# Regrouping the TensorE slots of the two adjacency passes into pairs that share one load group

A Trainium2 kernel in raw Bass, reviewed for correctness before it was run.

## The reference

~~~python
import numpy as np
import jax
import jax.numpy as jnp
def _softmax(x, axis=-1):
    return jax.nn.softmax(x, axis=axis)
def _gelu(x):
    return jax.nn.gelu(x, approximate=True)
def _silu(x):
    return jax.nn.silu(x)
def _sigmoid(x):
    return jax.nn.sigmoid(x)
def _layernorm(x, axis=-1, eps=1e-05):
    m = jnp.mean(x, axis=axis, keepdims=True)
    v = jnp.var(x, axis=axis, keepdims=True)
    return (x - m) / jnp.sqrt(v + eps)
def _scatter_add(tgt, idx, src, axis=0):
    return tgt.at[idx].add(src)
def _segment_sum(src, seg, n):
    return jax.ops.segment_sum(src, seg, n)
kernel_name = 'mk_adj_resnorm_d4_adj_r2_9ef2d0'
def setup_inputs(seed: int=0):
    np.random.seed(seed)
    _w = jnp.asarray
    def _rec_inputs():
        import jax
        import jax.numpy as jnp
        _gk = jax.random.key(seed)
        x = 0.0001732 + 1 * jax.random.normal(jax.random.fold_in(_gk, 1), (5120, 64), jnp.float32)
        _a = jax.random.bernoulli(jax.random.fold_in(_gk, 2), 0.003125, (5120, 5120))
        _af = _a.astype(jnp.float32)
        _af = _af * jax.random.uniform(jax.random.fold_in(_gk, 3), (5120, 5120), jnp.float32, 0.05, 0.02)
        adj = _af
        return (x, adj)
    x, adj = _rec_inputs()
    def _L0_gnn_setup():
        import jax, jax.numpy as jnp
        import numpy as np
        N_USERS = 2048
        N_ITEMS = 3072
        EMB = 64
        LN_EPS = 1e-05
        key = jax.random.key(seed)
        ks = jax.random.split(key, 10)
        N = N_USERS + N_ITEMS
        ego = jax.random.normal(ks[0], (N, EMB), jnp.float32)
        adj = (jax.random.uniform(ks[1], (N, N), jnp.float32) < 0.01).astype(jnp.float32) * 0.02
        xav = float(np.sqrt(6.0 / (EMB + EMB)))
        W_u = jax.random.uniform(ks[2], (EMB, EMB), jnp.float32, -xav, xav)
        W_i = jax.random.uniform(ks[3], (EMB, EMB), jnp.float32, -xav, xav)
        diag_u = jax.random.uniform(ks[4], (N_USERS,), jnp.float32, 0.99, 1.01)
        diag_i = jax.random.uniform(ks[5], (N_ITEMS,), jnp.float32, 0.99, 1.01)
        par_u = jax.random.uniform(ks[6], (2,), jnp.float32, 0.0, 0.99)
        par_i = jax.random.uniform(ks[7], (2,), jnp.float32, 0.0, 0.99)
        ln_gamma = jnp.ones((EMB,), jnp.float32)
        ln_beta = jnp.zeros((EMB,), jnp.float32)
        return {'ego_embeddings': ego, 'adj': adj, 'W_u': W_u, 'diag_u': diag_u, 'par_u': par_u, 'W_i': W_i, 'diag_i': diag_i, 'par_i': par_i, 'ln_gamma': ln_gamma, 'ln_beta': ln_beta}
    _L0_gnn_all = _L0_gnn_setup()
    _L0_gnn_in = {k: v for k, v in _L0_gnn_all.items() if k in ('W_u', 'diag_u', 'par_u', 'W_i', 'diag_i', 'par_i', 'ln_gamma', 'ln_beta')}
    del _L0_gnn_all
    def _L1_gnn_setup():
        import jax, jax.numpy as jnp
        import numpy as np
        N = 8192
        F_IN = 64
        F_OUT = 64
        key = jax.random.key(seed)
        k1, k2, k3 = jax.random.split(key, 3)
        x = jax.random.normal(k1, (N, F_IN), dtype=jnp.float32)
        adj = jax.random.randint(k2, (N, N), 0, 2).astype(jnp.float32)
        W = jax.random.normal(k3, (F_IN, F_OUT), dtype=jnp.float32) * (1.0 / np.sqrt(F_IN))
        b = jnp.zeros((F_OUT,), dtype=jnp.float32)
        return {'x': x, 'adj': adj, 'W': W, 'b': b}
    _L1_gnn_all = _L1_gnn_setup()
    _L1_gnn_in = {k: v for k, v in _L1_gnn_all.items() if k in ('W', 'b')}
    del _L1_gnn_all
    def _L2_gnn_setup():
        import jax, jax.numpy as jnp
        import numpy as np
        N = 5000
        DIM = 64
        F_CONST = 1.0
        B_CONST = 0.1
        R_CONST = 0.01
        key = jax.random.key(seed)
        k1, k2 = jax.random.split(key)
        t = jnp.zeros((1,), dtype=jnp.float32)
        x = jax.random.uniform(k1, (N, DIM), dtype=jnp.float32)
        A = jax.random.uniform(k2, (N, N), dtype=jnp.float32)
        return {'t': t, 'x': x, 'A': A}
    _L2_gnn_all = _L2_gnn_setup()
    _L2_gnn_in = {k: v for k, v in _L2_gnn_all.items() if k in ('t',)}
    del _L2_gnn_all
    def _L3_gnn_setup():
        import jax, jax.numpy as jnp
        import numpy as np
        N, D_IN, D_OUT = (4096, 64, 64)
        MAX_NEIGH = 100
        DECAY = 0.5
        key = jax.random.key(seed)
        k1, k2, k3, k4 = jax.random.split(key, 4)
        stdv = 1.0 / np.sqrt(D_OUT)
        inputs = {'input': jax.random.normal(k1, (N, D_IN), dtype=jnp.float32), 'adj': jax.random.randint(k2, (N, N), 0, 2).astype(jnp.float32), 'weight': jax.random.uniform(k3, (D_IN, D_OUT), minval=-stdv, maxval=stdv, dtype=jnp.float32), 'bias': jax.random.uniform(k4, (D_OUT,), minval=-stdv, maxval=stdv, dtype=jnp.float32)}
        return inputs
    _L3_gnn_all = _L3_gnn_setup()
    _L3_gnn_in = {k: v for k, v in _L3_gnn_all.items() if k in ('weight', 'bias')}
    del _L3_gnn_all
    return {'x': x, 'adj': adj, 'L0_gnn_W_u': _L0_gnn_in['W_u'], 'L0_gnn_diag_u': _L0_gnn_in['diag_u'], 'L0_gnn_par_u': _L0_gnn_in['par_u'], 'L0_gnn_W_i': _L0_gnn_in['W_i'], 'L0_gnn_diag_i': _L0_gnn_in['diag_i'], 'L0_gnn_par_i': _L0_gnn_in['par_i'], 'L0_gnn_ln_gamma': _L0_gnn_in['ln_gamma'], 'L0_gnn_ln_beta': _L0_gnn_in['ln_beta'], 'L1_gnn_W': _L1_gnn_in['W'], 'L1_gnn_b': _L1_gnn_in['b'], 'L2_gnn_t': _L2_gnn_in['t'], 'L3_gnn_weight': _L3_gnn_in['weight'], 'L3_gnn_bias': _L3_gnn_in['bias']}
def reference(x, adj, L0_gnn_W_u, L0_gnn_diag_u, L0_gnn_par_u, L0_gnn_W_i, L0_gnn_diag_i, L0_gnn_par_i, L0_gnn_ln_gamma, L0_gnn_ln_beta, L1_gnn_W, L1_gnn_b, L2_gnn_t, L3_gnn_weight, L3_gnn_bias):
    import jax
    import jax.numpy as jnp
    def _L0_gnn_ref(ego_embeddings, adj, W_u, diag_u, par_u, W_i, diag_i, par_i, ln_gamma, ln_beta):
        import jax, jax.numpy as jnp
        import numpy as np
        N_USERS = 2048
        N_ITEMS = 3072
        EMB = 64
        LN_EPS = 1e-05
        nu = diag_u.shape[0]
        res = ego_embeddings
        ego_u = ego_embeddings[:nu]
        ego_i = ego_embeddings[nu:]
        u = par_u[0] * par_u[1] * (diag_u[:, None] * ego_u @ W_u) + ego_u
        i = par_i[0] * par_i[1] * (diag_i[:, None] * ego_i @ W_i) + ego_i
        e = jnp.concatenate([u, i], axis=0)
        h = adj @ (adj.T @ e)
        mu = jnp.mean(h, axis=-1, keepdims=True)
        var = jnp.var(h, axis=-1, keepdims=True)
        out = (h - mu) * jax.lax.rsqrt(var + LN_EPS) * ln_gamma + ln_beta + res
        return out
    def _L1_gnn_ref(x, adj, W, b):
        import jax, jax.numpy as jnp
        import numpy as np
        N = 8192
        F_IN = 64
        F_OUT = 64
        deg = adj.sum(axis=0) + 1.0
        dinv = jnp.where(deg > 0, jax.lax.rsqrt(deg), 0.0)
        xw = x @ W
        z = dinv[:, None] * xw
        out = dinv[:, None] * (adj.T @ z + z) + b
        return jax.nn.relu(out)
    def _L2_gnn_ref(t, x, A):
        import jax, jax.numpy as jnp
        import numpy as np
        N = 5000
        DIM = 64
        F_CONST = 1.0
        B_CONST = 0.1
        R_CONST = 0.01
        Ax = A @ x
        outer = R_CONST * jnp.sum(x * Ax, axis=1, keepdims=True)
        return F_CONST - B_CONST * x - outer
    def _L3_gnn_ref(input, adj, weight, bias):
        import jax, jax.numpy as jnp
        import numpy as np
        N, D_IN, D_OUT = (4096, 64, 64)
        MAX_NEIGH = 100
        DECAY = 0.5
        support = input @ weight
        mask = (adj != 0).astype(support.dtype)
        rank = jnp.cumsum(mask, axis=1)
        deg = rank[:, -1:]
        k = jnp.minimum(deg, float(MAX_NEIGH))
        pos = rank - (deg - k)
        w = mask * jnp.where(pos > 0, DECAY ** (k - pos), 0.0)
        out = w @ support + bias
        return out
    x = _layernorm(x + _L0_gnn_ref(x, adj, L0_gnn_W_u, L0_gnn_diag_u, L0_gnn_par_u, L0_gnn_W_i, L0_gnn_diag_i, L0_gnn_par_i, L0_gnn_ln_gamma, L0_gnn_ln_beta), axis=-1)
    x = _layernorm(x + _L1_gnn_ref(x, adj, L1_gnn_W, L1_gnn_b), axis=-1)
    x = _layernorm(x + _L2_gnn_ref(L2_gnn_t, x, adj), axis=-1)
    x = _layernorm(x + _L3_gnn_ref(x, adj, L3_gnn_weight, L3_gnn_bias), axis=-1)
    return x
_drawn_inputs = setup_inputs
def setup_inputs(seed=0):
    import zlib
    import numpy as np
    out = dict(_drawn_inputs(seed))
    spreads = {'L0_gnn_ln_gamma': (1.0, 0.2), 'L0_gnn_ln_beta': (0.0, 0.1), 'L1_gnn_b': (0.0, 0.1)}
    factors = {'L0_gnn_diag_u': 8.0, 'L0_gnn_W_i': 5.56, 'L0_gnn_diag_i': 8.0}
    for name, (base, spread) in spreads.items():
        noise = np.random.default_rng([zlib.crc32(name.encode()), seed]).standard_normal(out[name].shape)
        drawn = base * np.exp(spread * noise) if base else spread * noise
        out[name] = jnp.asarray(drawn.astype(out[name].dtype))
    for name, factor in factors.items():
        out[name] = (out[name] * factor).astype(out[name].dtype)
    return out
~~~

## The kernel before

This version passed the check below.

Parts that the change does not touch are left out, as marked.

~~~python
from contextlib import ExitStack
import concourse.bass as bass
from concourse import mybir
P = 128
F32 = mybir.dt.float32
F32R = mybir.dt.float32r
BF16 = mybir.dt.bfloat16
I16 = mybir.dt.int16
FP8 = mybir.dt.float8e4
U8 = mybir.dt.uint8
ALU = mybir.AluOpType
ACT = mybir.ActivationFunctionType
AX_X = mybir.AxisListType.X
BANK = 512
LN_EPS = 1e-5
F_CONST, B_CONST, R_CONST = 1.0, 0.1, 0.01
MAX_NEIGH = 100
STEP = 128.0
W_UNIT = 2.0 ** (127 - MAX_NEIGH)
def resnorm_kernel(nc, x, adj, W_u, diag_u, par_u, W_i, diag_i, par_i, gamma, beta, W1, b1, W3, b3, out):
    N, F = x.shape
    K = N // P
    JP = 2
    PW = JP * P
    NP = N // PW
    KU = diag_u.shape[0] // P
    GK = 4
    NG = K // GK
    NS = K // 2
    BACK = 4
    SQRT_SLOT = 8
    NB = 5
    KB = K // NB
    RW = KB * P
    MS = RW // PW
    assert N == NB * 2 * BANK and NS == 2 * NB * JP and NP % 2 == 0 and NP >= 4 and 2 * F == P
    x_d = x.rearrange("(k p) f -> p k f", p=P)
    out_d = out.rearrange("(k p) f -> p k f", p=P)
    adj_d = adj.rearrange("(k p) c -> p k c", p=P)
    mask_d = nc.dram_tensor("mask_t", [NP, NB, P, JP * RW], U8, kind="Internal").ap()
    ctx = ExitStack()
    with ctx:
        def sb(name, shape, dt=F32):
            return ctx.enter_context(nc.sbuf_tensor(name, shape, dt))
        def sem(name):
            return ctx.enter_context(nc.semaphore(name))
# ... lines 47 to 49 left out
        at = [sb(f"at{i}", [P, JP, N]) for i in range(2)]
        nat = sb("nat", [P, K, PW])
        mask = nat[:, :, :].rearrange("p k c -> p (k c)").bitcast(FP8).rearrange("p (j r) -> p j r", j=K)
        hT = sb("hT", [P, NB * BANK])
        mstage = [hT[:, m * BANK:(m + 1) * BANK].bitcast(FP8) for m in range(NB)]
# ... lines 55 to 57 left out
        cy, cc = junk[:, 0:JP, :], junk[:, JP:2 * JP, :]
        tT = sb("tT", [P, PW])
        tv = [sb(f"tv{i}", [P, JP, F]) for i in range(2)]
        s2 = sb("s2", [P, K, 2 * F], F32R)
# ... lines 62 to 77 left out
        hacc = ctx.enter_context(nc.psum_tensor("hacc", [P, NB * BANK], F32))
        tacc = ctx.enter_context(nc.psum_tensor("tacc", [P, BANK], F32))
        turn = [ctx.enter_context(nc.psum_tensor(f"turn{i}", [P, BANK], F32)) for i in range(2)]
# ... lines 81 to 85 left out
        consts = sem("consts")
        nat_in = [sem(f"nat_in{i}") for i in range(NG)]
        mask_in = [sem(f"mask_in{i}") for i in range(NB)]
        mask_out = [sem(f"mask_out{i}") for i in range(NB)]
        out_done = sem("out_done")
        nat_used = [sem(f"nat_used{s}") for s in range(2)]
        tr_done = [sem(f"tr_done{s}") for s in range(2)]
        at_ready = [sem(f"at_ready{s}") for s in range(2)]
        tT_ready = [sem(f"tT_ready{s}") for s in range(2)]
        back_done = [sem(f"back_done{s}") for s in range(2)]
        tv_ready = [sem(f"tv_ready{s}") for s in range(2)]
        back_read = [tv_ready[0], sem("back_read1")]
        mask_made = sem("mask_made")
        u_ready = sem("u_ready")
# ... lines 100 to 132 left out
        FINISH, FSTEPS, FROOT = 4, 8, 5
        LEAD = 2 * KB
        (T_TURN, T_PRODUCT, T_OUTER, T_MEAN, T_CENTER, T_VAR, T_ROOT, T_INVERSE, T_END, T_XT, T_XT_OUT,
         T_XW, T_HIGH, T_LOW) = -1, 0, 1, 3, 4, 6, 7, 8, 10, 11, 12, 13, 14, 15
        def due(n, d):
            i, off = divmod(n + LEAD - d, KB)
            return [i] if off == 0 and 0 <= i < NB else []
        def bank_of(b):
            return hacc[:, b * BANK:(b + 1) * BANK]
        pw3 = [tacc, bank_of(0)]
        def order(s):
            return list(range(NB)) if s == 0 else list(range(NB - 1, -1, -1))
        block = ctx.enter_context(nc.Block())
        def wait_alone(eng, semaphore, value):
# ... lines 147 to 149 left out
        def _(sp):
# ... lines 151 to 167 left out
            def load(column, grp):
                sp.dma_start(nat[:, GK * grp:GK * (grp + 1), :],
                             adj_d[:, GK * grp:GK * (grp + 1), bass.ds(column, PW)]).then_inc(nat_in[grp], 16)
            def store_mask(p, m):
                sp.dma_start(mask_d[bass.ds(p, 1), m, :, :].rearrange("a p c -> p (a c)"),
# ... lines 173 to 182 left out
            with sp.Fori(0, NP - 1) as p:
                for m in range(NB):
                    wait_alone(sp, mask_made, p * NB + m + 1)
                    store_mask(p, m)
                    for grp in (2 * m, 2 * m + 1):
                        load_group(0, p, grp, (p + 1) * PW)
            for m in range(NB):
                sp.wait_ge(mask_made, (NP - 1) * NB + m + 1)
                store_mask(NP - 1, m)
            for grp in range(NG):
                load_group(1, 0, grp, (NP - 2) * PW)
            with sp.Fori(1, NP - 1) as p:
                for grp in range(NG):
                    load_group(1, p, grp, (p - 1) * PW)
            def load_mask(r, q):
                lo = NP - 4 * (q + 1)
# ... lines 199 to 207 left out
                    wait_alone(sp, w_used, (r - 1) * K + 8 * (q + 1))
                    load_mask(r, q)
            with sp.Fori(0, NB) as r:
                wait_alone(sp, y_ready, 2 * r + 2)
                sp.dma_start(out_d[:, bass.ds(r * KB, KB), :], xa[:, bass.ds(r * KB, KB), :]).then_inc(out_done, 16)
            sp.wait_ge(out_done, 16 * NB)
        @block.gpsimd
        def _(pool):
            pool.memset(W2[:, :, :], 0.0).then_inc(made_zero, 1)
            pool.memset(ident[:, :], 0.0).then_inc(consts, 1)
            pool.memset(center[:, :], -1.0 / F).then_inc(consts, 1)
            pool.memset(upto[:, :], -STEP).then_inc(consts, 1)
            pool.memset(rest[:, :], -STEP).then_inc(consts, 1)
            pool.wait_ge(consts, 4)
            pool.affine_select(out=ident[:, :], in_=ident[:, :], compare_op=ALU.not_equal, fill=1.0,
                               base=0, pattern=[[-1, P]], channel_multiplier=1).then_inc(consts, 1)
            pool.affine_select(out=upto[:, :], in_=upto[:, :], compare_op=ALU.is_ge, fill=0.0,
                               base=0, pattern=[[-1, P]], channel_multiplier=1).then_inc(consts, 1)
            pool.affine_select(out=rest[:, :], in_=rest[:, :], compare_op=ALU.is_ge, fill=0.0,
                               base=0, pattern=[[1, P]], channel_multiplier=-1).then_inc(consts, 1)
            pool.wait_ge(consts, 7)
            pool.memset(center[0:F, F:P], 0.0).then_inc(consts, 1)
            pool.memset(center[F:P, 0:F], 0.0).then_inc(consts, 1)
            pool.wait_ge(consts, 9)
            pool.affine_select(out=center[:, :], in_=center[:, :], compare_op=ALU.not_equal, fill=1.0 - 1.0 / F,
                               base=0, pattern=[[-1, P]], channel_multiplier=1).then_inc(consts, 1)
            pool.affine_select(out=upto[:, :], in_=upto[:, :], compare_op=ALU.not_equal, fill=STEP * MAX_NEIGH,
                               base=0, pattern=[[-1, P]], channel_multiplier=1).then_inc(consts, 1)
            pool.affine_select(out=rest[:, :], in_=rest[:, :], compare_op=ALU.not_equal,
                               fill=-STEP * (MAX_NEIGH + 1),
                               base=0, pattern=[[-1, P]], channel_multiplier=1).then_inc(consts, 1)
            for b in range(NB):
                pool.wait_ge(in_x[b], 16)
            pool.wait_ge(in_late, 16 * 8)
            pool.tensor_scalar(xb[:, :, :], xa[:, :, :], 2.0, None, ALU.mult).then_inc(u_ready, 1)
            pool.wait_ge(u_ready, 1)
            pool.tensor_tensor(xb[:, :, :], xb[:, :, :],
                               rows[:, 1, :].rearrange("p (a f) -> p a f", a=1).broadcast_to([P, K, F]),
                               ALU.add).then_inc(u_ready, 1)
            for n in range(-LEAD, K):
                for i in due(n, T_OUTER):
                    b, w = order(1)[i], hg[i % 2][:, :, :]
                    pool.wait_ge(outer_ready, i + 1)
                    outer = sm[:, 6, b * KB:(b + 1) * KB].rearrange("p (n a) -> p n a", a=1).broadcast_to([P, KB, F])
                    pool.tensor_tensor(w, xb[:, b * KB:(b + 1) * KB, :], outer, ALU.subtract).then_inc(less_outer, 1)
                for i in due(n, T_CENTER):
                    w = hg[i % 2][:, :, :]
                    pool.wait_ge(cen_ready, NB + i + 1)
                    if i:
                        pool.wait_ge(var_ready, NVARS0 + NP + i)
                    pool.tensor_tensor(junk[:, :, :], w, w, ALU.mult).then_inc(sq3_ready, 1)
            pool.wait_ge(xt_done[2], NB)
            pool.tensor_tensor(xb[:, :, :], xb[:, :, :],
                               rows[:, 3, :].rearrange("p (a f) -> p a f", a=1).broadcast_to([P, K, F]),
                               ALU.add).then_inc(xb3_ready, 1)
        @block.tensor
        def _(pe):
            mm = nc.tensor.matmul
            def turned(dst, src):
                return mm(dst, src, ident[0:src.shape[0], 0:src.shape[0]], start=True, stop=True, is_transpose=True)
            def turn_x(n, i, b, src, dst):
                pe.wait_ge(*((in_x[b], 16) if n == 0 else (x_ready[n], i + 1)))
                for q in range(KB // 2):
                    k = b * KB + 2 * q
                    last = turned(dst[:, q * P:(q + 1) * P], src[:, k:k + 2, :].rearrange("p k f -> p (k f)"))
                last.then_inc(xt_done[n], 1)
            def project_x(n, i, dst, weight):
                pe.wait_ge(xT_ready[n], i + 1)
                for q in range(KB // 2):
                    last = mm(dst[:, q * P:(q + 1) * P], xT[i % 2][:, q, :],
                              W2[:, weight, :], start=True, stop=True)
                last.then_inc(xw_done[n], 1)
            def first_product(s, p, k):
                h = k % 2
                return mm(tacc[h * F:(h + 1) * F, 0:PW], ez[:, k, :], nat[:, k, :],
                          start=(k < 2), stop=(k >= K - 2), skip_group_check=True)
            def second_product(s, which, n, first, last_panel=False):
                c, j = n // JP, n % JP
                for h in range(2):
                    last = mm(hacc[h * F:(h + 1) * F, c * BANK:(c + 1) * BANK], tv[which][:, j, :],
                              at[which][:, j, (2 * c + h) * BANK:(2 * c + h + 1) * BANK],
                              start=(first and j == 0), stop=(last_panel and j == JP - 1), skip_group_check=True)
                return last
            def buf(s, par_):
                return par_ if s == 0 else 1 - par_
            def back(s, p, par_):
                pe.wait_ge(tT_ready[s], p)
                for j in range(JP):
                    last = turned(turn[(par_ + BACK) % 2][:, j * P:(j + 1) * P], tT[:, j * P:(j + 1) * P])
                last.then_inc(back_done[s], 1)
            def slot(s, p, par_, q, first, transposes, second_first, second=True):
                idx = q + (q >= BACK)
                if q == BACK and not first:
                    if transposes:
                        pe.wait_ge(at_ready[s], p * NS + BACK - 2 + 1)
                    back(s, p, par_)
                if q % 2 == 0:
                    pe.wait_ge(nat_in[q // 2], 16 * (p + 1) if s == 0 else 16 * (p + NP))
                if transposes:
                    if idx == BACK + 2 and not first:
                        pe.wait_ge(back_read[s], p)
                    elif idx == BACK + 2:
                        pe.wait_ge(at_ready[s], BACK - 2 + 1)
                    elif not (first and q < 2):
                        prev = p * NS + (q - 2 if q < BACK or q > BACK + 1 else q - 1)
                        pe.wait_ge(at_ready[s], prev + 1)
                    bank = turn[(par_ + idx) % 2]
                    for kk in range(2):
                        for j in range(JP):
                            last = turned(bank[:, j * PW + kk * P:j * PW + (kk + 1) * P],
                                          nat[:, 2 * q + kk, j * P:(j + 1) * P])
                    last.then_inc(tr_done[s], 1)
                if first and q % (KB // 2) == 0:
                    pe.wait_ge(v_ready[s], q // (KB // 2) + 1)
                if q == 0 and not first:
                    pe.wait_ge(tT_ready[s], p)
                for kk in range(2):
                    last = first_product(s, p, 2 * q + kk)
                if q % 2 == 1:
                    last.then_inc(nat_used[s], 1)
                if second and not first:
                    each = 1 if transposes else 2
                    start = NS - NB * JP // each
                    if q == start:
                        pe.wait_ge(tv_ready[s], p)
                    if q >= start:
                        for n in range(each * (q - start), each * (q - start + 1)):
                            second_product(s, (buf(s, par_) + 1) % 2, n, second_first)
            def panel(s, p, par_, transposes=True, second_first=False, second=True):
                for q in range(NS):
                    slot(s, p, par_, q, False, transposes, second_first, second)
            def panels(s):
                panel(s, 1, 1, s == 0, True)
                if s == 1:
                    pe.sem_inc(tr_done[s], 2 * NS)
                with pe.Fori(1, NP // 2 - 1) as h:
                    panel(s, 2 * h, 0)
                    panel(s, 2 * h + 1, 1)
                panel(s, NP - 2, 0)
                panel(s, NP - 1, 1, second=False)
                pe.wait_ge(at_ready[s], NP * NS)
                back(s, NP, 0)
                banks, early = order(s), (2, 3)[s]
                def bank_adds(p, c, last_panel):
                    for j in range(JP):
                        last = second_product(s, buf(s, p % 2), c * JP + j, False, last_panel)
                    return last
                pe.wait_ge(tv_ready[s], NP - 1)
                for c in banks[:early]:
                    bank_adds(NP - 2, c, False)
                pe.wait_ge(tv_ready[s], NP)
                for i, c in enumerate(banks):
                    if i >= early:
                        bank_adds(NP - 2, c, False)
                    bank_adds(NP - 1, c, True).then_inc(bank_done[s], 1)
                    if i in (1, 2):
                        turn_group(s, i - 1)
            def turn_group(s, i):
                c = order(s)[i]
                if s == 0 and i == 0:
                    pe.wait_ge(centerg_ready, 1)
                pe.wait_ge(hT_ready[s], i + 1)
                if i >= 2:
                    pe.wait_ge(*((sq_ready, max(2 * (i - 2), 1)) if s == 0 else (h_read, i - 1)))
                for q in range(4):
                    src = hT[:, c * BANK + q * P:c * BANK + (q + 1) * P]
                    dst = turn[i % 2][:, q * P:(q + 1) * P]
                    last = mm(dst, src, center[:, :], start=True, stop=True) if s == 0 else turned(dst, src)
                last.then_inc(h_back[s], 1)
                if s == 0:
                    for q in range(4):
                        last = mm(hacc[:, c * BANK + q * P:c * BANK + (q + 1) * P],
                                  hT[:, c * BANK + q * P:c * BANK + (q + 1) * P], centerg[:, :], start=True, stop=True)
                    last.then_inc(hg_back, 1)
            pe.wait_ge(consts, 12)
            turn_x(0, 0, 0, xa, bank_of(0))
            for b in range(NB):
                if b + 1 < NB:
                    turn_x(0, b + 1, b + 1, xa, bank_of(b + 1))
                users = b * KB < KU
                pe.wait_ge(in_Wu if users else in_Wi, 16 * 2)
                project_x(0, b, bank_of(b), 0 if users else 1)
                if b == 0:
                    pe.wait_ge(in_factors, 16 * 4)
                    turned(tacc[:, 0:K], dg[:, :]).then_inc(dg_done, 1)
            for q in range(NS):
                slot(0, 0, 0, q, True, True, False)
            panels(0)
            for b in range(NB):
                if b + 2 < NB:
                    turn_group(0, b + 2)
                ready = [(b - 1) * KB // 2 + q for q in range(KB // 2)] if b else []
                for q in ready[:2]:
                    slot(1, 0, 0, q, True, False, False)
                turn_x(1, b, b, xb, bank_of(b))
                for q in ready[2:]:
                    slot(1, 0, 0, q, True, False, False)
                pe.wait_ge(in_late, 16 * 8)
                project_x(1, b, bank_of(b), 2)
            for q in range((NB - 1) * KB // 2, NS):
                slot(1, 0, 0, q, True, False, False)
            panels(1)
            def weigh(r, n):
                for c in range(2):
                    pe.wait_ge(w_ready, (r * K + n) * 2 + c + 1)
                    last = mm(acc[c], s2[:, K - 1 - n, :], wr[c][n % 2][:, :], start=(n == 0), stop=(n == K - 1),
                              skip_group_check=True)
                last.then_inc(w_used, 1)
            def turn_out(r):
                for c in range(2):
                    pe.wait_ge(oT_ready[c], r + 1)
                    for q in range(4):
                        last = turned(turn[c][:, q * P:(q + 1) * P], hT[:, c * BANK + q * P:c * BANK + (q + 1) * P])
                    last.then_inc(o_back, 1)
            def groups_step(n):
                for i in due(n, T_TURN):
                    if i >= 2:
                        turn_group(1, i)
                for i in due(n, T_XT):
                    if i == 0:
                        pe.wait_ge(hT_ready[1], NB)
                    if i >= 2:
                        pe.wait_ge(v_ready[2], i - 1)
                    turn_x(2, i, order(1)[i], xb, pw3[i % 2])
                for i in due(n, T_XW):
                    project_x(2, i, pw3[i % 2], 3)
            def row_group(r, first):
                for n in range(K):
                    j = K - 1 - n
                    if n % 8 == 0:
                        wait_alone(pe, mask_in[n // 8], r * 16 + 16)
                    for c in range(2):
                        cols = slice(c * BANK, (c + 1) * BANK)
                        if n > 0 or not first:
                            wait_alone(pe, bits_ready, (r * K + n - 1) * 2 + c + 1)
                        if n > 0:
                            mm(cnt[c], rest[:, :], mask[:, j + 1, cols], start=False, stop=False,
                               skip_group_check=True)
                        mm(cnt[c], upto[:, :], mask[:, j, cols], start=(n == 0), stop=False,
                           skip_group_check=True).then_inc(cnt_done, 1)
                    if n == 1 and not first:
                        turn_out(r - 1)
                    if n % KB == 1 and first:
                        pe.wait_ge(v_ready[2], n // KB + 1)
                    if n > 0:
                        weigh(r, n - 1)
                    elif not first:
                        weigh(r - 1, K - 1)
                    if first:
                        groups_step(n)
            for n in range(-LEAD, 0):
                groups_step(n)
            row_group(0, True)
            with pe.Fori(1, NB) as r:
                row_group(r, False)
            weigh(NB - 1, K - 1)
            turn_out(NB - 1)
        @block.scalar
        def _(act):
            copy = ACT.Copy
            def root(i, at_, n):
                act.wait_ge(var_ready, i + 1)
                nc.scalar.activation(sm[:, 3, at_:at_ + n], sm[:, 2, at_:at_ + n], ACT.Sqrt).then_inc(sd_ready, 1)
            def squares(i, semaphore, value, src, at_):
                act.wait_ge(semaphore, value)
                if i:
                    act.wait_ge(sq_ready, i)
                for k in range(KB):
                    last = nc.scalar.activation(junk[:, k, :],
                                                src[:, k, :] if len(src.shape) == 3 else src[:, k // 4, k % 4, :], ACT.Square,
                                                accum_out=sm[:, 1, at_ + k:at_ + k + 1])
                last.then_inc(sq_ready, 1)
            def turned_out(n, i, src):
                act.wait_ge(xt_done[n], i + 1)
                if i >= 2:
                    act.wait_ge(xw_done[n], i - 1)
                nc.scalar.activation(xT[i % 2][:, :, :].rearrange("p q i -> p (q i)"), src,
                                     copy).then_inc(xT_ready[n], 1)
            def panel(s, p, par_, first, reused):
                for q in range(NS):
                    idx = q + (q >= BACK)
                    if q == 0 and reused and s == 0:
                        act.wait_ge(mask_made, (p - 1) * NB)
                    act.wait_ge(tr_done[s], p * NS + q + 1)
                    nc.scalar.activation(at[par_ if s == 0 else 1 - par_][:, :, q * PW:(q + 1) * PW],
                                         turn[(par_ + idx) % 2][:, :].rearrange("p (j c) -> p j c", j=JP),
                                         copy).then_inc(at_ready[s], 1)
                    if q == SQRT_SLOT and s == 1 and not first:
                        root(NVARS0 + p - 1, 0, JP)
            def bank_out(s, i):
                c = order(s)[i]
# ... lines 499 to 501 left out
            for b in range(NB):
                turned_out(0, b, bank_of(b))
            panel(0, 0, 0, True, False)
            panel(0, 1, 1, False, False)
            with act.Fori(1, NP // 2) as h:
                panel(0, 2 * h, 0, False, True)
                panel(0, 2 * h + 1, 1, False, True)
            root(0, 0, K)
            for m in range(NB):
# ... lines 511 to 513 left out
            for t in range(NB + 2):
                if t + 2 < NB:
                    bank_out(0, t + 2)
                if t < NB:
                    squares(max(2 * t - 1, 0), h_back[0], t + 1,
                            turn[t % 2][:, :].rearrange("p (q h f) -> p h q f", q=4, h=2), t * KB)
                if t >= 2:
                    turned_out(1, t - 2, bank_of(t - 2))
                if 1 <= t <= NB:
                    squares(min(2 * t, 2 * NB - 1), cen_ready, t, hg[(t - 1) % 2], (t - 1) * KB)
                if t <= NB:
                    root(1 + t, max(t - 1, 0) * KB, (1 if t in (0, NB) else 2) * KB)
            act.wait_ge(mask_made, NP * NB)
            act.sem_inc(at_ready[1], 2 * NS)
            root(NVARS0, 0, JP)
            with act.Fori(1, NP // 2) as h:
                panel(1, 2 * h, 0, False, True)
                panel(1, 2 * h + 1, 1, False, True)
            root(NVARS0 + NP - 1, 0, JP)
            for i in range(NB):
# ... lines 534 to 544 left out
            def row_group(r, first):
                for n in range(K):
                    for c in range(2):
                        act.wait_ge(cnt_done, (r * K + n) * 2 + c + 1)
                        nc.scalar.activation(wbits[c][n % 2], cnt[c], ACT.Relu).then_inc(bits_ready, 1)
                    if n == 0 and not first:
                        sums_out(r - 1)
                    if first:
                        groups_step(n)
                    for c in range(2):
                        if n == FINISH + 16 * c + 2 * FROOT + 1 and not first:
                            root(NVARS0 + NVARS1 + 2 * (r - 1) + c, c * KB // 2, KB // 2)
            def sums_out(r):
                act.wait_ge(w_used, r * K + K)
                nc.scalar.activation(hT[:, 0:BANK], acc[0], copy).then_inc(oT_ready[0], 1)
            for n in range(-LEAD, 0):
                groups_step(n)
            row_group(0, True)
            with act.Fori(1, NB) as r:
                row_group(r, False)
            sums_out(NB - 1)
            root(NVARS0 + NVARS1 + 2 * (NB - 1), 0, KB)
        @block.vector
        def _(dve):
            V = nc.vector
# ... lines 570 to 600 left out
            def group(t, b):
                return t[:, b * KB:(b + 1) * KB, :]
            def bank(b):
                return hacc[:, b * BANK:(b + 1) * BANK].rearrange("p (n f) -> p n f", n=KB)
            for b in range(NB):
                dve.wait_ge(xw_done[0], b + 1)
                if b >= 2:
                    dve.wait_ge(v_ready[0], b - 1)
                link(V.tensor_tensor(hg[b % 2][:, :, :], bank(b), over_f(g[:, b * KB:(b + 1) * KB], KB), ALU.mult))
                dve.wait_ge(in_x[b], 16)
                V.tensor_tensor(group(ez, b), hg[b % 2][:, :, :], group(xa, b), ALU.add).then_inc(v_ready[0], 1)
            def take(s, p):
                dve.wait_ge(nat_used[s], (p + 1) * NG)
                return V.tensor_copy(tT[:, :], tacc[:, 0:PW]).then_inc(tT_ready[s], 1)
            def halves(par_):
                return turn[(par_ + BACK) % 2][:, 0:PW].rearrange("p (j h f) -> p j f h", j=JP, h=2)
            def masks(p, par_, m, first):
                rows_ = slice(m * RW, (m + 1) * RW)
                dve.wait_ge(at_ready[0], p * NS + MS * (m + 1))
                if not first:
                    dve.wait_ge(mask_out[m], p * 16)
                V.tensor_reduce(degp[:, bass.ds(p * JP, JP), m], at[par_][:, :, rows_], AX_X, ALU.add)
                V.tensor_scalar(mstage[m].rearrange("p (j r) -> p j r", j=JP), at[par_][:, :, rows_], 0.0, None,
                                ALU.not_equal, saturate=False).then_inc(mask_made, 1)
            def panel0(p, par_, first):
                if not first:
                    dve.wait_ge(back_done[0], p)
                    V.tensor_reduce(tv[1 - par_][:, :, :], halves(par_), AX_X, ALU.add).then_inc(tv_ready[0], 1)
                for m in range(NB - 1):
                    masks(p, par_, m, first)
                take(0, p)
                masks(p, par_, NB - 1, first)
            panel0(0, 0, True)
            panel0(1, 1, False)
            dve.wait_ge(in_late, 16 * 8)
            dve.wait_ge(consts, 12)
            V.tensor_tensor(centerg[:, :].rearrange("p (n f) -> p n f", n=2), center[:, :].rearrange("p (n f) -> p n f", n=2),
                            over_n(rows[:, 0, :], 2), ALU.mult).then_inc(centerg_ready, 1)
            with dve.Fori(1, NP // 2) as h:
                panel0(2 * h, 0, False)
                panel0(2 * h + 1, 1, False)
            dve.wait_ge(back_done[0], NP)
            V.tensor_reduce(tv[1][:, :, :], halves(0), AX_X, ALU.add).then_inc(tv_ready[0], 1)
            dve.wait_ge(mask_made, NP * NB)
            link(V.tensor_reduce(sm[:, 0, :], degp[:, :, :], AX_X, ALU.add))
# ... lines 646 to 650 left out
            def turned_group(s, i):
                dve.wait_ge(h_back[s], i + 1)
                return turn[i % 2][:, :].rearrange("p (q h f) -> p h q f", q=4, h=2)
            def by_half(t):
                return t.rearrange("p (h q) f -> p h q f", h=2)
            def first_norm_ends(b):
# ... lines 657 to 661 left out
                for h in range(2):
                    src = bank(b).rearrange("p (q h) f -> p h q f", h=2)[:, h, :, :]
                    ins = V.tensor_tensor(w[:, 4 * h:4 * h + 4, :], src, over_f(u[:, 4 * h:4 * h + 4], 4), ALU.mult)
                link(ins)
                link(V.tensor_tensor(w, w, group(xb, b), ALU.add))
                less_mean(w, b * KB, KB).then_inc(cen_ready, 1)
            def make_z(b):
                dve.wait_ge(xw_done[1], b + 1)
                V.tensor_tensor(group(ez, b), bank(b), over_f(dinv[:, b * KB:(b + 1) * KB], KB),
                                ALU.mult).then_inc(v_ready[1], 1)
            dve.wait_ge(u_ready, 2)
            for t in range(NB + 2):
                lo, n = max(t - 1, 0) * KB, (1 if t in (0, NB) else 2) * KB
                if 1 <= t <= NB:
                    first_norm_ends(t - 1)
# ... lines 677 to 682 left out
                if 1 <= t <= NB:
                    b = t - 1
                    V.tensor_tensor(group(xb, b), hg[b % 2][:, :, :], over_f(sm[:, 5, b * KB:(b + 1) * KB], KB),
                                    ALU.mult).then_inc(x_ready[1], 1)
            def x2_of(p, par_, column_block):
                y, sq = cy, cc
                dve.wait_ge(back_done[1], p)
                blk = bass.ds(column_block, JP)
                V.tensor_reduce(y, halves(par_), AX_X, ALU.add).then_inc(back_read[1], 1)
                dve.wait_ge(back_read[1], p)
                link(V.tensor_tensor(y, y, ez[:, blk, :], ALU.add))
                link(V.tensor_tensor(y, y, over_f(dinv[:, blk], JP), ALU.mult))
# ... lines 695 to 700 left out
                u = inverse_root(NVARS0 + p - 1, 0, JP)
                dst = tv[par_][:, :, :]
                V.tensor_tensor(dst, y, over_f(u, JP), ALU.mult).then_inc(tv_ready[1], 1)
                dve.wait_ge(tv_ready[1], p)
                V.tensor_copy(xa[:, blk, :], dst)
                link(V.tensor_scalar(sq, dst, -B_CONST, F_CONST, ALU.mult, ALU.add))
# ... lines 707 to 765 left out
            HK = KB // 2
            def finish(r, c, i, chunks=1):
# ... lines 768 to 771 left out
                if i == 0:
                    for cc_ in range(c, c + chunks):
                        dve.wait_ge(o_back, r * 2 + cc_ + 1)
                        ins = V.tensor_reduce(hg[0][:, cc_ * HK:(cc_ + 1) * HK, :],
                                              turn[cc_][:, :].rearrange("p (q h f) -> p q f h", q=4, h=2), AX_X, ALU.add)
                    link(ins)
                elif i == 1:
                    link(V.tensor_tensor(o, o, xb[:, blk, :], ALU.add))
                elif i == 2:
                    link(V.tensor_reduce(mean, o, AX_X, ALU.add))
                    link(V.tensor_scalar(mean, mean, 1.0 / F, None, ALU.mult))
                elif i == 3:
                    link(V.tensor_tensor(o, o, over_f(mean, n), ALU.subtract))
                elif i == 4:
                    link(V.tensor_tensor(sq, o, o, ALU.mult))
                elif i == FROOT:
                    link(V.tensor_reduce(ss, sq, AX_X, ALU.add))
                    variance(c * HK, n)
                elif i == 6:
                    inverse_root(NVARS0 + NVARS1 + r * 2 + c, c * HK, n)
                elif i == 7:
                    V.tensor_tensor(xa[:, blk, :], o, over_f(sm[:, 5, c * HK:c * HK + n], n),
                                    ALU.mult).then_inc(y_ready, chunks)
                    dve.wait_ge(y_ready, r * 2 + c + chunks)
            FINISH_LINKS = 2 * (1 + 1 + 2 + 1 + 1 + 1 + 4)
            def row_group(r, first):
                for n in range(K):
# ... lines 799 to 801 left out
                    if first:
                        groups_step(n)
                    if n == 0 and not first:
                        sums_out(r - 1)
                    for c in range(2):
                        i, odd = divmod(n - FINISH - 16 * c, 2)
                        if not first and not odd and 0 <= i < FSTEPS:
                            finish(r - 1, c, i)
            def sums_out(r):
                dve.wait_ge(w_used, r * K + K)
                V.tensor_copy(hT[:, BANK:2 * BANK], acc[1]).then_inc(oT_ready[1], 1)
            row_group(0, True)
            dve.wait_ge(xb3_ready, 1)
            before = done[0]
            with dve.Fori(1, NB) as r:
                done[0] = before + (r - 1) * FINISH_LINKS
                row_group(r, False)
            done[0] = before + (NB - 1) * FINISH_LINKS
            sums_out(NB - 1)
            for i in range(FSTEPS):
                finish(NB - 1, 0, i, 2)
_INS = ['x', 'adj', 'L0_gnn_W_u', 'L0_gnn_diag_u', 'L0_gnn_par_u', 'L0_gnn_W_i', 'L0_gnn_diag_i', 'L0_gnn_par_i',
        'L0_gnn_ln_gamma', 'L0_gnn_ln_beta', 'L1_gnn_W', 'L1_gnn_b', 'L3_gnn_weight', 'L3_gnn_bias']
def kernel(**inputs):
# ... lines 826 to 828 left out
    from concourse.bass_utils import run_bass_kernel_spmd as _run
    nc = _bacc.Bacc("TRN2", target_bir_lowering=False, num_devices=1)
    arrays, args = {}, []
    for name in _INS:
        a = _np.ascontiguousarray(inputs[name])
        arrays[f"in_{name}"] = a
        args.append(nc.dram_tensor(f"in_{name}", a.shape, _mybir.dt.from_np(a.dtype), kind="ExternalInput").ap())
    shape = inputs['x'].shape
    args.append(nc.dram_tensor("out_x", shape, F32, kind="ExternalOutput").ap())
# ... lines 838 to 841 left out
~~~

## The change

Each load group of `nat` holds four row tiles, which is two slots. The PE stream now handles them together: one load wait, the transposes of both slots, then both slots' first products and then their second products, so that like instructions run in longer stretches. In the pair where `tT` is turned back, the second slot's transposes move behind the products, so that VectorE can read the turned panel meanwhile. The first panel of pass 1, which transposes nothing, now calls only the first-product helper.

~~~diff
--- before.py
+++ after.py
@@ -294,49 +294,62 @@
                 pe.wait_ge(tT_ready[s], p)
                 for j in range(JP):
                     last = turned(turn[(par_ + BACK) % 2][:, j * P:(j + 1) * P], tT[:, j * P:(j + 1) * P])
                 last.then_inc(back_done[s], 1)
-            def slot(s, p, par_, q, first, transposes, second_first, second=True):
+            def load_is_there(s, p, q):
+                pe.wait_ge(nat_in[q // 2], 16 * (p + 1) if s == 0 else 16 * (p + NP))
+            def transpose_slot(s, p, par_, q, first):
                 idx = q + (q >= BACK)
-                if q == BACK and not first:
-                    if transposes:
-                        pe.wait_ge(at_ready[s], p * NS + BACK - 2 + 1)
-                    back(s, p, par_)
-                if q % 2 == 0:
-                    pe.wait_ge(nat_in[q // 2], 16 * (p + 1) if s == 0 else 16 * (p + NP))
-                if transposes:
-                    if idx == BACK + 2 and not first:
-                        pe.wait_ge(back_read[s], p)
-                    elif idx == BACK + 2:
-                        pe.wait_ge(at_ready[s], BACK - 2 + 1)
-                    elif not (first and q < 2):
-                        prev = p * NS + (q - 2 if q < BACK or q > BACK + 1 else q - 1)
-                        pe.wait_ge(at_ready[s], prev + 1)
-                    bank = turn[(par_ + idx) % 2]
-                    for kk in range(2):
-                        for j in range(JP):
-                            last = turned(bank[:, j * PW + kk * P:j * PW + (kk + 1) * P],
-                                          nat[:, 2 * q + kk, j * P:(j + 1) * P])
-                    last.then_inc(tr_done[s], 1)
+                if idx == BACK + 2 and not first:
+                    pe.wait_ge(back_read[s], p)
+                elif idx == BACK + 2:
+                    pe.wait_ge(at_ready[s], BACK - 2 + 1)
+                elif not (first and q < 2):
+                    prev = p * NS + (q - 2 if q < BACK or q > BACK + 1 else q - 1)
+                    pe.wait_ge(at_ready[s], prev + 1)
+                bank = turn[(par_ + idx) % 2]
+                for kk in range(2):
+                    for j in range(JP):
+                        last = turned(bank[:, j * PW + kk * P:j * PW + (kk + 1) * P],
+                                      nat[:, 2 * q + kk, j * P:(j + 1) * P])
+                last.then_inc(tr_done[s], 1)
+            def first_slot(s, p, q, first):
                 if first and q % (KB // 2) == 0:
                     pe.wait_ge(v_ready[s], q // (KB // 2) + 1)
                 if q == 0 and not first:
                     pe.wait_ge(tT_ready[s], p)
                 for kk in range(2):
                     last = first_product(s, p, 2 * q + kk)
                 if q % 2 == 1:
                     last.then_inc(nat_used[s], 1)
+            def second_slot(s, p, par_, q, each, second_first):
+                start = NS - NB * JP // each
+                if q == start:
+                    pe.wait_ge(tv_ready[s], p)
+                if q >= start:
+                    for n in range(each * (q - start), each * (q - start + 1)):
+                        second_product(s, (buf(s, par_) + 1) % 2, n, second_first)
+            def two_slots(s, p, par_, q, first, transposes, second_first, second=True):
+                turning = q == BACK and not first
+                load_is_there(s, p, q)
+                if turning:
+                    if transposes:
+                        pe.wait_ge(at_ready[s], p * NS + BACK - 2 + 1)
+                    back(s, p, par_)
+                if transposes:
+                    transpose_slot(s, p, par_, q, first)
+                    if not turning:
+                        transpose_slot(s, p, par_, q + 1, first)
+                for i in (q, q + 1):
+                    first_slot(s, p, i, first)
                 if second and not first:
-                    each = 1 if transposes else 2
-                    start = NS - NB * JP // each
-                    if q == start:
-                        pe.wait_ge(tv_ready[s], p)
-                    if q >= start:
-                        for n in range(each * (q - start), each * (q - start + 1)):
-                            second_product(s, (buf(s, par_) + 1) % 2, n, second_first)
+                    for i in (q, q + 1):
+                        second_slot(s, p, par_, i, 1 if transposes else 2, second_first)
+                if transposes and turning:
+                    transpose_slot(s, p, par_, q + 1, first)
             def panel(s, p, par_, transposes=True, second_first=False, second=True):
-                for q in range(NS):
-                    slot(s, p, par_, q, False, transposes, second_first, second)
+                for q in range(0, NS, 2):
+                    two_slots(s, p, par_, q, False, transposes, second_first, second)
             def panels(s):
                 panel(s, 1, 1, s == 0, True)
                 if s == 1:
                     pe.sem_inc(tr_done[s], 2 * NS)
@@ -389,24 +402,24 @@
                 project_x(0, b, bank_of(b), 0 if users else 1)
                 if b == 0:
                     pe.wait_ge(in_factors, 16 * 4)
                     turned(tacc[:, 0:K], dg[:, :]).then_inc(dg_done, 1)
-            for q in range(NS):
-                slot(0, 0, 0, q, True, True, False)
+            for q in range(0, NS, 2):
+                two_slots(0, 0, 0, q, True, True, False)
             panels(0)
             for b in range(NB):
                 if b + 2 < NB:
                     turn_group(0, b + 2)
                 ready = [(b - 1) * KB // 2 + q for q in range(KB // 2)] if b else []
                 for q in ready[:2]:
-                    slot(1, 0, 0, q, True, False, False)
+                    first_slot(1, 0, q, True)
                 turn_x(1, b, b, xb, bank_of(b))
                 for q in ready[2:]:
-                    slot(1, 0, 0, q, True, False, False)
+                    first_slot(1, 0, q, True)
                 pe.wait_ge(in_late, 16 * 8)
                 project_x(1, b, bank_of(b), 2)
             for q in range((NB - 1) * KB // 2, NS):
-                slot(1, 0, 0, q, True, False, False)
+                first_slot(1, 0, q, True)
             panels(1)
             def weigh(r, n):
                 for c in range(2):
                     pe.wait_ge(w_ready, (r * K + n) * 2 + c + 1)
~~~

## The check

The check is the build for the chip, then a run in the instruction-level simulator with its race detector on. The run must end, and the outputs must be finite and agree with the reference within bounds. The ways it can end:

A. it passes
B. a data race: two accesses to the same memory (SBUF, PSUM or DRAM) that nothing orders, a PSUM bank conflict among them
C. a semaphore race: a wait that different increments can meet, or an increment or clear that is not ordered with a wait and can change what the wait sees
D. deadlock or hang: instructions wait on each other for ever, whether the build finds the cycle, the simulator stops, or the run times out
E. NaN or inf turns up in an output or on the way
F. wrong values: finite, but they differ from the reference by more than the check allows
G. a read of memory that was never written or still holds another tile's data, or an access out of bounds
H. the build refuses the kernel: no space, an operand or instruction that the hardware rules do not allow, or a check of the builder such as low-precision accumulation
I. the chip stops the program with an error

## The review, before the run

Constants: K=40, NS=20, NG=10, NP=20, NB=5, BACK=4, MS=4. Load group g of `nat` holds slots 2g and 2g+1. The hidden body of `load_group` is taken to wait on `nat_used[s]` for `p * NG + grp + 1`, the only release that the semaphore names suggest.

**`nat`: PE reads against SP loads (highest risk).** `first_slot` releases a group with `last.then_inc(nat_used[s], 1)` at odd q. Before, both slots' transposes came ahead of that increment, and TensorE matmuls complete in program order (the Trainium skill, "TensorE: Matmul & The Clock Gate"), so the increment covered every read of the group. It covers nothing issued later.

In the turning pair (q=4) the order is now: `back`, transposes 4, first products 4 and 5 (the increment to p·10+3), then `if transposes and turning: transpose_slot(s, p, par_, q + 1, first)`. The last step reads `nat[:, 10:12, :]`, in group 2, after the release. It also first waits for `back_read[s]`.

- Pass 0 is protected by another path. SP loads groups 2 and 3 only after `mask_made` reaches p·5+2. `masks(p, ., 1)` waits for `at_ready[0]` at p·20+8, so ACT has evacuated slots 0 to 7 and transposes 5 are finished.
- Pass 1 has no such gate. Its loop is only `for grp in range(NG): load_group(1, p, grp, (p - 1) * PW)`. For p=2, the first transposing panel, SP may overwrite group 2 once `nat_used[1]` is 23, while transposes 20..23 of that group are still waiting for `back_read[1]` ≥ 2. Their `tr_done` and `at_ready` increments do not reach SP. The same holds for p=2..18. Second products start at q=10, so none lie between the release and the late transposes.

DMA write and PE read are unordered there. The timing may be lucky and leave the values right, but a happens-before detector should still object.

**Dropped load wait at pass 1, p=0.** `first_slot(1, 0, q, True)` no longer waits for `nat_in`. The old value was 16·NP=320, which PE already waited for in pass 0's panel 19. Later loads need `nat_used[1]`. Safe.

**`turn` banks.** There are 21 uses per transposing panel where `first` is false, counting `back`.
- Transposes 0 and 1 wait for p·20−1 and p·20, the previous users of their banks.
- `back` waits for p·20+3, and transposes 4 wait for p·20+4.
- Transposes 5 wait for `back_read` ≥ p before reusing the turned-back bank.
- Transposes 6 and 7 wait for p·20+5 and p·20+6.
- At pass 1, p=2, transposes 1 now precede the `tT_ready` wait that used to order them behind VectorE's read of `turn[1]`. The wait for `tv_ready[1]` ≥ 1 at q=15 of panel 1 already orders that.

Safe.

**`tacc`.** Slot 0 still waits for `tT_ready` before products overwrite it, and the first panel still waits for `v_ready`. Start and stop flags are unchanged. Safe.

**`at`, `tv`, `hacc`.** Second products start at q=10 with `each`=1 and at q=15 with `each`=2. `second_slot` is called for both q and q+1, so the odd start is met. All second products of panel p precede transposes 0 of panel p+1, which gate ACT's overwrite of `at`. Safe.

**Deadlock.** The load wait now precedes `back`, but group 2's load depends only on the previous panel's masks and products. In pass 1, ACT's root after slot 8 needs `var_ready`, which follows `back`. Transposes 11 wait for slot 9's copy behind that root. No cycle.

**Counts.** Per transposing panel there are 20 `tr_done`, 10 `nat_used` and, where `first` is false, 1 `back_done`, as before. Pass 1's first panel still gives 10 `nat_used`.

**Numerics, shapes and dtypes.** The accumulation order into each PSUM location and all operands are unchanged.

Least trusted: the deferred `transpose_slot` of the turning pair in pass 1 against SP's reload of group 2.

Chances: A 10%, B 81%, C 1%, D 3%, E 0.5%, F 3%, G 0.5%, H 0.5%, I 0.5%.

Forecast: B.

## The result

The version failed with a data race.

~~~text
RaceCondition: Single-core race (core 0)
WRITE(nat) without proper synchronization with prior op READ(nat) which is PE instruction #3098, but this WRITE is only synchronized with PE instructions through #3097. The current op is SDMA packets on HWDGE queue of SP (qSPDynamicHW) engines 0,1,2,3,4,5,6,7,8,9,10,11,12,13,14,15 (#343 on engine 0).
Prior Instruction I-1987 :  PE Matmult wait:S[back_read1]>=R[PE_tmp_1923] out=[dt.float32@turn0_set:[[512, 128], [1, 128]]] in=[dt.float32@ident_set:[[128, 128], [1, 128]], dt.float32@nat_set+2560:[[10240, 128], [1, 128]]] start_tensor_calc=True stop_tensor_calc=True is_transpose=True tile_size=(128, 128) tile_position=(0, 0) 
Current Instruction I-274 :  SP DMACopy out=[dt.float32@nat_set+2048:[[10240, 128], [256, 4], [1, 256]], R64[SP_bcreg0_lo:SP_bcreg0_hi]] in=[dt.float32@in_adj_set:R[SP_tmp_272][[5120, 128], [655360, 4], [1, 256]], R64[SP_bcreg0_lo:SP_bcreg0_hi]] queue=qSPDynamicHW mode=Copy oob_is_err=True cce_op=AluOpType.bypass single_packet=False ant_dge_precooked=True  update:S[nat_in2]+=16
~~~

## The repair

A later version passed the same check. Against the failing version:

~~~diff
--- before.py
+++ after.py
@@ -331,27 +331,27 @@
             def two_slots(s, p, par_, q, first, transposes, second_first, second=True):
                 turning = q == BACK and not first
                 load_is_there(s, p, q)
                 if turning:
                     if transposes:
                         pe.wait_ge(at_ready[s], p * NS + BACK - 2 + 1)
                     back(s, p, par_)
                 if transposes:
                     transpose_slot(s, p, par_, q, first)
-                    if not turning:
-                        transpose_slot(s, p, par_, q + 1, first)
-                for i in (q, q + 1):
-                    first_slot(s, p, i, first)
+                if transposes and not turning:
+                    transpose_slot(s, p, par_, q + 1, first)
+                first_slot(s, p, q, first)
+                if transposes and turning:
+                    transpose_slot(s, p, par_, q + 1, first)
+                first_slot(s, p, q + 1, first)
                 if second and not first:
                     for i in (q, q + 1):
                         second_slot(s, p, par_, i, 1 if transposes else 2, second_first)
-                if transposes and turning:
-                    transpose_slot(s, p, par_, q + 1, first)
             def panel(s, p, par_, transposes=True, second_first=False, second=True):
                 for q in range(0, NS, 2):
                     two_slots(s, p, par_, q, False, transposes, second_first, second)
             def panels(s):
                 panel(s, 1, 1, s == 0, True)
                 if s == 1:
                     pe.sem_inc(tr_done[s], 2 * NS)
                 with pe.Fori(1, NP // 2 - 1) as h:
                     panel(s, 2 * h, 0)
~~~

## Which parts matter

Each of these was run through the same check:

- only the part of the repair at lines 340 to 343 (from `if not turning:`) of the failing version: failed with a data race ("PsumBankConflict: PSUM bank conflict (core 0): Activation READ(turn1) and the earlier PE WRITE(turn1) both use PSUM bank 7, partitions 0-31, and nothing orders them: the earlier instruction is PE instruction #203 and engine Activation is only synchronized with PE instructions through #197. Two engines may not access one 2048-byte PSUM bank within the same 32-partition quadrant at the same time, reads included and whether or not their bytes overlap (here partitions 0-127 on PE and 0-127 on Activation): the bank is one single-ported RAM per partition and t")
- only the part of the repair at lines 347 to 348 (from `if transposes and turning:`) of the failing version: failed with a data race ("PsumBankConflict: PSUM bank conflict (core 0): Activation READ(turn1) and the earlier DVE READ(turn1) both use PSUM bank 7, partitions 0-31, and nothing orders them: the earlier instruction is DVE instruction #26 and engine Activation is only synchronized with DVE instructions through #23. Two engines may not access one 2048-byte PSUM bank within the same 32-partition quadrant at the same time, reads included and whether or not their bytes overlap (here partitions 0-127 on DVE and 0-127 on Activation): the bank is one single-ported RAM per partition and ")

## Why

**The fault.** `first_slot` frees a load group of `nat` at its odd slot, with `last.then_inc(nat_used[s], 1)`. The changed `two_slots` runs `for i in (q, q + 1): first_slot(s, p, i, first)` and only afterwards, in the pair at q=4, `if transposes and turning: transpose_slot(s, p, par_, q + 1, first)`. That call still reads row tiles 10 and 11 of group 2. An increment on an earlier PE instruction says nothing of these later reads.

**The message.** The read is at `nat_set+2560`. One row tile is 256 elements, so this is tile 10: slot 5, its first transpose. The wait on `back_read1` puts it in pass 1. The output `turn0` fits `turn[(par_ + idx) % 2]` with `par_` 0 and `idx` 6. The write at `nat_set+2048` covers tiles 8 to 11, and it updates `nat_in2`: group 2.

**Counting PE matmuls in the failing version.**
- Projections (41) and panel 0 (120) end at 161.
- Panels 1 to 18 of pass 0 take 142 each, which ends at 2717. Panel 19 takes 122 and ends at 2839.
- The last `back` (2), the bank sums (40) and two groups turned (16) end at 2897.
- The part between the passes takes 104 and ends at 3001.
- Panel 1 of pass 1 takes 62 and ends at 3063.
- In panel 2 (h=1), slots 0 to 3 end at 3087, `back` at 3089, transposes 4 at 3093, and first products 4 and 5 at 3097.

So #3097 is the product that carries `nat_used`, and #3098 is the first late transpose. The write is "only synchronized with PE instructions through #3097", which is exactly that increment. The wait inside `load_group` is left out above, but this boundary fits a wait on `nat_used`.

Pass 0 has the same order on PE but raised no report before #3098. There SP also waits for `mask_made`, which comes after ACT has copied slot 5.

**The repair.** It puts the call between `first_slot(s, p, q, first)` and `first_slot(s, p, q + 1, first)`, and deletes the late call. All reads of the group now precede the increment on the in-order PE stream. This cures the missing order and does not merely silence the check. The wait for `back_read` stays, and one slot's products still stand between `back` and transposes 5.

The runs of parts show that this is one move in two halves.
- Only the addition: transposes 5 are issued twice. In panel 1 of pass 0 the first copy ends at #197, two products follow, and the second copy ends at #203. These are the two numbers in the message. The second copy rewrites `turn1` with no order against ACT's copy of it.
- Only the deletion: transposes 5 are missing. ACT's wait for slot 5 is then met by transposes 6. ACT reads `turn1` without the order behind DVE's read of the turned-back panel that the `back_read` wait had given.

Writing `if transposes and not turning:` in place of the nested `if not turning:` means the same and has nothing to do with the fault.

**Not settled.** The read is the prior operation in the report, so in that run it came before the write. Whether the values would have been right to the end is not run.

## On a chip

The order is missing on a chip too: if VectorE met `back_read` late enough for the DMA's data to land first, transposes 5 would turn columns of the next panel, which gives wrong sums. The Trainium skill ("Trainium Architecture — The Big Picture") calls unsynced concurrent access to the same memory a real hazard. How often the DMA would win depends on timing that nothing above measures.

## The review in hindsight

The review named the fault and the letter. The step that decided it was to set the new place of the `nat_used` increment against every PE read of the group: "It covers nothing issued later", followed by the order in the pair at q=4.

It then asked, for each pass, what else holds SP back. It found `mask_made` in pass 0 and nothing in pass 1. The report agrees in pass, panel and group: it came at the first transposing panel of pass 1, p=2, after pass 0 had raised none. The review marked its assumption on the left-out `load_group` body, and the boundary at #3097 fits it.

No real flaw is seen in the argument. The `turn` waits, `tacc` and the counts, which it closed as safe, stand in the passing version as well.

## What to carry to other kernels

When instructions are regrouped on one engine, list every reader of each buffer on that engine and check that the increment that frees the buffer sits on the last of them, on a later instruction that the engine itself executes or on a drain, or else behind a wait or drain that covers those reads; a trailing `nop` with neither before it does not serve. Do so for each caller or pass: here a second semaphore, `mask_made`, covered the early release in pass 0, and none did in pass 1. A move has two halves, and here either alone raced: the repeated transposes rewrote a `turn` bank with no order against ACT's copy of it, and the missing ones let ACT's wait be met by a later slot's `tr_done`.
